# A change to a kernel

A Trainium2 kernel in raw Bass. Each change is traced through the code before it is run; then its result is given, and at the end why.

## The inputs

The reference program's inputs, by name, type and shape:

~~~text
x: float32 [64, 128, 384]
adj: float32 [64, 128, 128]
L0_gnn_Wq: float32 [384, 384]
L0_gnn_Wk: float32 [384, 384]
L0_gnn_Wv: float32 [384, 384]
L0_gnn_bv: float32 [384]
L0_gnn_Wo: float32 [384, 384]
L0_gnn_bo: float32 [384]
L1_gnn_Wl: float32 [2, 384, 384]
L1_gnn_bl: float32 [2, 384]
L1_gnn_Ws: float32 [2, 384, 384]
L1_gnn_bs: float32 [2, 384]
L1_gnn_Wr: float32 [2, 384, 384]
L1_gnn_br: float32 [2, 384]
L1_gnn_ln_w: float32 [2, 384]
L1_gnn_ln_b: float32 [2, 384]
L2_gnn_W_left: float32 [2, 384, 384]
L2_gnn_W_right: float32 [2, 384, 384]
L2_gnn_W_lin: float32 [2, 384, 384]
L2_gnn_b_lin: float32 [2, 384]
L2_gnn_ln_a: float32 [2, 384]
L2_gnn_ln_b: float32 [2, 384]
L3_gnn_Wq: float32 [384, 384]
L3_gnn_bq: float32 [384]
L3_gnn_Wk: float32 [384, 384]
L3_gnn_bk: float32 [384]
L3_gnn_Wv: float32 [384, 384]
L3_gnn_bv: float32 [384]
L3_gnn_beta: float32 []
~~~

## The kernel

This version passes the check below. Parts that the changes do not touch are left out, as marked.

~~~python
from contextlib import ExitStack
import concourse.bass as bass
from concourse import mybir
F32 = mybir.dt.float32
F32R = mybir.dt.float32r
ALU = mybir.AluOpType
ACT = mybir.ActivationFunctionType
AX = mybir.AxisListType
P = 128
D = 384
C = D // P
G = 2
T = G * P
# ... lines 14 to 18 left out
class Signal:
    def __init__(self, sem, per, base):
        self.sem, self.per, self.base = sem, per, base
class Signals:
    START = 32
    def __init__(self, nc, ctx, pairs):
        self.nc, self.ctx, self.pairs = nc, ctx, pairs
        self.count, self.sems, self.open, self.fresh = {}, {}, [], []
    def sem(self, name, start):
        if name not in self.sems:
            self.sems[name] = self.ctx.enter_context(self.nc.semaphore(name))
            self.count[name] = start
            if start:
                self.fresh.append(self.sems[name])
        return self.sems[name]
    def __call__(self, name, per):
        sem = self.sem(name, self.START)
        self.open.append((name, per))
        return Signal(sem, per, self.count[name])
    def once(self, name, n):
# ... lines 39 to 51 stand in the diff
        self.open = []
def at(signal, k, j):
    return signal.base + signal.per * k + j
def dma_at(signal, k, parity):
    return signal.base + signal.per * (k - parity) + 2 * signal.per
class Split:
    def __init__(self, hi, lo):
        self.hi, self.lo = hi, lo
def product(nc, out, left, right, first=True, last=True):
    n = len(left)
    for c in range(n):
        (lh, ll), (rh, rl) = left[c], right[c]
        nc.tensor.matmul(out, lh, rh, start=first and c == 0, stop=False)
        nc.tensor.matmul(out, lh, rl, start=False, stop=False)
        ins = nc.tensor.matmul(out, ll, rh, start=False, stop=last and c == n - 1)
    return ins
def steps(engine, pairs):
    with engine.Fori(0, (pairs - 2) // 2) as i:
        for parity in range(2):
            yield 2 * i + parity, parity, True
    yield pairs - 2, 0, False
def late_steps(engine, pairs):
    with engine.Fori(0, (pairs - 4) // 2) as i:
        yield 2 * i + 1, 1
        yield 2 * i + 2, 0
# ... lines 77 to 122 stand in the diff
        return self.buffer[:, bass.ds(G * (k & (self.SLOTS - 1)), G), :]
    def graph(self, k, g):
        return self.buffer[:, bass.ds(G * (k & (self.SLOTS - 1)) + g, 1), :][:, 0, :]
    def wait_loaded(self, engine, k, parity):
        engine.wait_ge(self.loaded[parity].sem, dma_at(self.loaded[parity], k, parity))
    def load(self, sp, norm, k, parity):
        sp.wait_ge(self.stored[parity].sem, dma_at(self.stored[parity], k - self.SLOTS, parity))
        sp.sem_inc(self.core.unwatched.sem, 1)
        sp.wait_ge(norm.ready.sem, at(norm.ready, k - 1, 0))
# ... lines 132 to 143 stand in the diff
        self.xhat = ctx.enter_context(nc.sbuf_tensor(f"{tag}_xhat", [P, G, D], F32))
        self.stats = ctx.enter_context(nc.sbuf_tensor(f"{tag}_in_stats", [P, G, 6], F32))
        self.moments = ctx.enter_context(nc.sbuf_tensor(f"{tag}_in_moments", [P, G, 2], F32))
        self.log = ctx.enter_context(nc.sbuf_tensor(f"{tag}_in_log", [P, G], F32))
        self.rstd = ctx.enter_context(nc.sbuf_tensor(f"{tag}_in_rstd", [P, G], F32))
        self.stats_done = core.signals("in_stats_done", G)
        self.var_ready = core.signals("in_var_ready", G)
        self.log_done = core.signals("in_log_done", 1)
        self.rstd_ready = core.signals("in_rstd_ready", 1)
        self.ready = core.signals("xhat_ready", G)
    def dve_moments(self, dve, k, parity):
# ... lines 155 to 158 left out
        for g in range(G):
            dve.wait_ge(self.stats_done.sem, at(self.stats_done, k, g + 1))
            dve.sem_inc(self.core.unwatched.sem, 1)
# ... lines 162 to 169 left out
    def dve_xhat(self, dve, k):
        nc = self.nc
        dve.wait_ge(self.rstd_ready.sem, at(self.rstd_ready, k, 1))
# ... lines 173 to 179 stand in the diff
    tag = "l0" if is_first else "l3"
    with ExitStack() as ctx:
        def sb(name, shape, dt=F32):
            return ctx.enter_context(nc.sbuf_tensor(f"{tag}_{name}", shape, dt))
        bv = sb("bv", [P, D])
        consts = [(bv[:, :], core.dram[biases[0]].partition_broadcast(P))]
        if is_first:
            bo = sb("bo", [P, D])
            consts.append((bo[:, :], core.dram[biases[1]].partition_broadcast(P)))
        else:
            bqk_raw = sb("bqk_raw", [P, 2, C])
            bqk = sb("bqk", [P, 2, C])
            beta = sb("beta", [P, 1])
# ... lines 193 to 201 stand in the diff
        kT = sb("kT", [P, 2, C, T])
        v = sb("v", [P, 2, G, HEADS, HP])
# ... lines 204 to 214 left out
        if is_first:
            oT = Split(sb("oT_hi", [P, G, C, P], F32R), sb("oT_lo", [P, G, C, P], F32R))
            xb = sb("xb", [P, G, D])
        SO = ctx.enter_context(nc.psum_tensor(f"{tag}_SO", [P, R, BANK], F32))
        S = SO[:, :, 0:C * P].rearrange("p r (c k) -> p r c k", c=C)
        O = SO[:, :, C * P:C * P + C * HP].rearrange("p r (c e) -> p r c e", c=C)
        back = [ctx.enter_context(nc.psum_tensor(f"{tag}_back{j}", [P, BANK], F32)) for j in range(2)]
        front = [ctx.enter_context(nc.psum_tensor(f"{tag}_front{j}", [P, BANK], F32)) for j in range(2)]
        sig = core.signals
        FI = 4
        BI = 5 if is_first else 3
# ... lines 226 to 243 left out
        ones_set = core.signals.once("ones_set", 1)
        if is_first:
# ... lines 246 to 249 left out
        else:
            x_done = sig("x_done", G)
            bias_step = sig("bias_step", 2)
# ... lines 253 to 259 stand in the diff
            def load_adj(k, parity):
                sp.wait_ge(bias_ready.sem, at(bias_ready, k - 1, 0))
                sp.sem_inc(core.unwatched.sem, 1)
                sp.dma_start(adj[:, parity, :, :],
                             core.dram["adj"][bass.ds(G * k, G), :, :].rearrange("g p d -> p g d")
                             ).then_inc(adj_in[parity].sem, 16)
            def store(k, parity):
                if is_first:
                    for n in OUT:
                        sp.wait_ge(back_free[n % 2].sem, at(back_free[n % 2], k, n // 2 + 1))
                        sp.sem_inc(core.unwatched.sem, 1)
                else:
# ... lines 272 to 289 stand in the diff
                pe.wait_ge(front_free[n % 2].sem, at(front_free[n % 2], k, n // 2))
                return front[n % 2]
# ... lines 292 to 294 left out
            def transpose_h(k):
                pe.wait_ge(norm.ready.sem, at(norm.ready, k, G))
                for n, chunks in enumerate(((0, 1), (2,))):
                    slot = take_front(k, n)
                    for i, c in enumerate(chunks):
                        for g in range(G):
                            ins = nc.tensor.transpose(slot[:, i * T + g * P:i * T + (g + 1) * P],
                                                      norm.xhat[:, g, c * P:(c + 1) * P], core.ident[:, :])
                    ins.then_inc(front_full[n % 2].sem, 1)
            def project(k, which, o_c):
                w, n = weights[which], 2 + 2 * which + o_c // 2
                if o_c == 1:
                    slot = front[n % 2][:, T:2 * T]
                else:
                    if which == 0 and o_c == 0:
# ... lines 310 to 312 left out
                ins = product(nc, slot, [(w.hi[:, c, f], w.lo[:, c, f]) for c in range(C)],
                              [(hT.hi[:, c, :], hT.lo[:, c, :]) for c in range(C)])
                if o_c > 0:
                    ins.then_inc(front_full[n % 2].sem, 1)
            def values(k, g):
# ... lines 318 to 320 left out
                product(nc, slot[:, 0:D], [(hT.hi[:, c, t], hT.lo[:, c, t]) for c in range(C)],
                        [(wv.hi[:, c, :], wv.lo[:, c, :]) for c in range(C)]).then_inc(front_full[n % 2].sem, 1)
# ... lines 323 to 363 left out
            def project_out(k, g):
                wo = weights[3]
                pe.wait_ge(back_free[O_T[g] % 2].sem, at(back_free[O_T[g] % 2], k, O_T[g] // 2 + 1))
                n = OUT[g]
                slot = take_back(k, n)
                product(nc, slot[:, 0:D], [(oT.hi[:, g, c, :], oT.lo[:, g, c, :]) for c in range(C)],
# ... lines 370 to 377 stand in the diff
            scores(0, 0, 0, 0)
            for k, parity, more in steps(pe, NP):
# ... lines 380 to 387 left out
                if is_first:
# ... lines 389 to 440 left out
        def _(act):
            def high_h(k):
                for n, chunks in enumerate(((0, 1), (2,))):
                    act.wait_ge(front_full[n].sem, at(front_full[n], k, 1))
                    src = front[n][:, 0:len(chunks) * T].rearrange("p (c t) -> p c t", t=T)
                    nc.scalar.activation(hT.hi[:, chunks[0]:chunks[-1] + 1, :], src, ACT.Relu).then_inc(hi_ready.sem, 1)
            def copy_qk(k, parity, which, half):
                n = 2 + 2 * which + half
                dst = (qT, kT)[which]
                chunks = ((0, 1), (2,))[half]
                act.wait_ge(front_full[n % 2].sem, at(front_full[n % 2], k, n // 2 + 1))
                if is_first:
                    src = front[n % 2][:, 0:len(chunks) * T].rearrange("p (c t) -> p c t", t=T)
                    ins = nc.scalar.activation(dst[:, parity, chunks[0]:chunks[-1] + 1, :], src, ACT.Copy,
                                               scale=scale if which == 0 else 1.0)
                else:
                    for i, c in enumerate(chunks):
                        ins = nc.scalar.activation(dst[:, parity, c, :], front[n % 2][:, i * T:(i + 1) * T],
                                                   ACT.Identity, bias=bqk[:, which, c:c + 1],
                                                   scale=scale if which == 0 else 1.0)
# ... lines 461 to 467 left out
            def copy_probsT(k, g, c):
                n = PROBS_T[g][c]
                act.wait_ge(back_full[n % 2].sem, at(back_full[n % 2], k, n // 2 + 1))
                nc.scalar.activation(probsT[:, g, c].rearrange("p r k -> p (r k)"), back[n % 2][:, :],
                                     ACT.Copy).then_inc(back_free[n % 2].sem, 1)
            def high_o(k, g):
                n = O_T[g]
# ... lines 475 to 486 stand in the diff
                for half in range(2):
                    copy_qk(0, 0, which, half)
            high_h(1)
            for k, parity, more in steps(act, NP):
# ... lines 491 to 504 left out
                if more:
                    norm.act_rstd(act, k + 2)
                copy_probsT(k, 1, 2)
                if is_first:
                    high_o(k, 0)
                    high_o(k, 1)
                if more:
                    high_h(k + 2)
            k = NP - 1
# ... lines 514 to 522 left out
        def _(dve):
            def low_h(k):
                for n, chunks in enumerate(((0, 1), (2,))):
                    dve.wait_ge(hi_ready.sem, at(hi_ready, k, n + 1))
                    cs = slice(chunks[0], chunks[-1] + 1)
                    src = front[n][:, 0:len(chunks) * T].rearrange("p (c t) -> p c t", t=T)
                    nc.vector.scalar_tensor_tensor(out=hT.lo[:, cs, :], in0=src, scalar=0.0,
                                                   in1=hT.hi[:, cs, :].bitcast(F32), op0=ALU.max,
                                                   op1=ALU.subtract).then_inc(front_free[n].sem, 1)
# ... lines 532 to 555 left out
            def normalise(k, g):
# ... lines 557 to 561 left out
                if is_first:
# ... lines 563 to 571 left out
            def low_o(k, g):
                n = O_T[g]
                dve.wait_ge(oT_hi_ready.sem, at(oT_hi_ready, k, g + 1))
                nc.vector.tensor_tensor(oT.lo[:, g].rearrange("p c t -> p (c t)"), back[n % 2][:, 0:D],
                                        oT.hi[:, g].rearrange("p c t -> p (c t)").bitcast(F32), ALU.subtract
                                        ).then_inc(back_free[n % 2].sem, 1)
            def update_x(k, g):
                xg = x.graph(k, g)
                if is_first:
# ... lines 581 to 585 left out
                else:
                    dve.wait_ge(o_ready.sem, at(o_ready, k, g + 1))
                    nc.vector.tensor_tensor(xg, xg, o[:, g].rearrange("p c r e -> p (c r e)"), ALU.add
# ... lines 589 to 597 stand in the diff
            low_h(1)
            for k, parity, more in steps(dve, NP):
# ... lines 600 to 604 left out
                if is_first:
                    if more:
                        norm.dve_moments(dve, k + 2, parity)
# ... lines 608 to 611 left out
                    if more:
                        norm.dve_xhat(dve, k + 2)
# ... lines 614 to 617 left out
                    if more:
                        low_h(k + 2)
                else:
                    if more:
                        norm.dve_moments(dve, k + 2, parity)
# ... lines 623 to 642 left out
            if is_first:
                low_o(k, 1)
            update_x(k, 1)
        @block.gpsimd
        def _(pool):
            def add_bo(k, parity):
                x.wait_loaded(pool, k, parity)
                for g in range(G):
                    n = OUT[g]
                    pool.wait_ge(back_free[n % 2].sem, at(back_free[n % 2], k - 1, n // 2 + 1))
                    nc.gpsimd.tensor_tensor(xb[:, g, :], x.graph(k, g), bo[:, :],
                                            ALU.add).then_inc(xb_ready.sem, 1)
            def make_bias(k, parity):
                wait_in(pool, adj_in, k, parity)
                pool.wait_ge(s_taken.sem, at(s_taken, k - 1, 0))
                pool.sem_inc(core.unwatched.sem, 1)
                if is_first:
                    nc.gpsimd.tensor_scalar(bias[:, parity], adj[:, parity], 2.0, 0.0, ALU.mult, ALU.add
                                            ).then_inc(bias_ready.sem, 1)
                    return
                nc.gpsimd.tensor_scalar(bias[:, parity], adj[:, parity], 0.0, -9e15, ALU.is_le, ALU.mult
                                        ).then_inc(bias_step.sem, 1)
                nc.gpsimd.tensor_scalar(adj[:, parity], adj[:, parity], beta[:, 0:1], 0.0, ALU.mult, ALU.add
                                        ).then_inc(bias_step.sem, 1)
                pool.wait_ge(bias_step.sem, at(bias_step, k, 2))
# ... lines 668 to 673 stand in the diff
                if is_first:
                    add_bo(k, parity)
            if is_first:
                add_bo(NP - 1, 1)
    sig.end_phase()
class Stage:
    def __init__(self, nc, core, ctx, kind, index, weights, biases, norm):
        self.nc, self.core, self.kind, self.index, self.norm = nc, core, kind, index, norm
        self.weights, self.biases = weights, biases
        tag = f"{'first' if index == 0 else 'second'}"
        self.name = f"l{kind}_{tag}"
        sig = lambda n, per: core.signals(f"{tag}_{n}", per)
        def sb(name, shape, dt=F32):
            return ctx.enter_context(nc.sbuf_tensor(f"{self.name}_{name}", shape, dt))
        self.hT_f = sb("hT", [P, C, T])
        self.hT = Split(sb("hT_hi", [P, C, T], F32R), sb("hT_lo", [P, C, T], F32R))
# ... lines 690 to 726 left out
        self.ctx = ps("ctx")
# ... lines 728 to 766 left out
    def h_copied(self, engine, k):
        for slot in range(2):
            engine.wait_ge(self.free[slot].sem, at(self.free[slot], k, 1))
    def adj_loaded(self, engine, k, parity):
        engine.wait_ge(self.adj_in[parity].sem, dma_at(self.adj_in[parity], k, parity))
    def load_adj(self, sp, k, parity):
        sp.wait_ge(self.E_ready.sem, at(self.E_ready, k - 1, 0))
        sp.sem_inc(self.core.unwatched.sem, 1)
        sp.dma_start(self.adj[:, parity, :, :],
                     self.core.dram["adj"][bass.ds(G * k, G), :, :].rearrange("g p d -> p g d")
                     ).then_inc(self.adj_in[parity].sem, 16)
        if self.kind == 2:
            sp.dma_start(self.adjT[:, parity, :, :],
                         self.core.dram["adjT"][bass.ds(G * k, G), :, :].rearrange("g p d -> p g d")
                         ).then_inc(self.adj_in[parity].sem, 16)
    def pe_transpose_h(self, pe, k):
        nc = self.nc
        src, ready = self.source
# ... lines 785 to 792 left out
    def pe_linear(self, pe, k, w, g, n):
        slot = self.take(pe, k, n)
        t = slice(g * P, (g + 1) * P)
        product(self.nc, slot[:, 0:D], [(self.hT.hi[:, c, t], self.hT.lo[:, c, t]) for c in range(C)],
                [(w.hi[:, c, :], w.lo[:, c, :]) for c in range(C)]).then_inc(self.full[n % 2].sem, 1)
# ... lines 798 to 863 left out
    def act_h(self, act, k):
        nc = self.nc
        for n, chunks in enumerate(((0, 1), (2,))):
            act.wait_ge(self.full[n].sem, at(self.full[n], k, 1))
            for i, c in enumerate(chunks):
                src = self.ring[n][:, i * T:(i + 1) * T]
# ... lines 870 to 876 left out
        nc.scalar.activation(self.hT.hi[:, :, :], self.hT_f[:, :, :], ACT.Copy).then_inc(self.hi_ready.sem, 1)
# ... lines 878 to 892 left out
    def act_messages(self, act, k, side, half):
# ... lines 894 to 896 left out
        nc.scalar.activation(self.mT[:, side, chunks[0]:chunks[-1] + 1, :],
                             self.ring[n % 2][:, 0:len(chunks) * T].rearrange("p (c t) -> p c t", t=T),
                             ACT.Copy).then_inc(self.free[n % 2].sem, 1)
# ... lines 900 to 916 left out
    def dve_low_h(self, dve, k):
        dve.wait_ge(self.hi_ready.sem, at(self.hi_ready, k, 1))
        self.nc.vector.tensor_tensor(self.hT.lo[:, :, :], self.hT_f[:, :, :], self.hT.hi[:, :, :].bitcast(F32),
                                     ALU.subtract).then_inc(self.lo_ready.sem, 1)
# ... lines 921 to 949 left out
    def dve_side(self, dve, k, g, i):
        n = 2 + 3 * g + i
        dve.wait_ge(self.full[n % 2].sem, at(self.full[n % 2], k, n // 2 + 1))
        self.nc.vector.tensor_tensor((self.left, self.right)[i][:, g, :], self.ring[n % 2][:, 0:D],
                                     self.biases[i][:, :], ALU.add).then_inc(self.free[n % 2].sem, 1)
    def dve_triangles(self, dve, k):
        nc = self.nc
        dve.wait_ge(self.ET_full.sem, at(self.ET_full, k, 1))
        src = self.U[:, T:2 * T].rearrange("p (g i) -> p g i", g=G)[:, :, None, :].to_broadcast([P, G, 2, P])
        mask = self.core.triangles[:, None, :, :].to_broadcast([P, G, 2, P])
        nc.vector.tensor_tensor(self.ET[:, :, :, :], src, mask, ALU.mult).then_inc(self.ET_ready.sem, 1)
# ... lines 961 to 981 left out
    def dve_context(self, dve, k, g):
# ... lines 983 to 999 left out
        dve.sem_inc(self.core.unwatched.sem, 1)
        nc.vector.bn_aggr(self.moments[:, g, :], self.stats[:, g, :]).then_inc(self.var_ready.sem, 1)
    def dve_normalise(self, dve, k):
# ... lines 1003 to 1011 left out
        for g in range(G):
            nc.vector.tensor_scalar(self.t[:, g, :], self.c[:, g, :], self.moments[:, g, 0:1], self.rstd[:, g:g + 1],
                                    ALU.subtract, ALU.mult).then_inc(self.t_ready.sem, 1)
    def pool_self(self, pool, k):
        nc = self.nc
        pool.wait_ge(self.diag_ready.sem, at(self.diag_ready, k, 1))
        pool.sem_inc(self.core.unwatched.sem, 1)
# ... lines 1019 to 1027 left out
    def pool_w(self, pool, k, parity):
# ... lines 1029 to 1031 left out
        pool.sem_inc(self.core.unwatched.sem, 1)
        nc.gpsimd.affine_select(out=self.w[:, parity, :, 0, :], in_=self.adjT[:, parity], compare_op=ALU.is_ge, fill=0.0,
                                base=0, pattern=[[0, G], [-1, P]], channel_multiplier=1
                                ).then_inc(self.w_ready.sem, 1)
        nc.gpsimd.affine_select(out=self.w[:, parity, :, 1, :], in_=self.adj[:, parity], compare_op=ALU.is_gt, fill=0.0,
                                base=0, pattern=[[0, G], [1, P]], channel_multiplier=-1
                                ).then_inc(self.w_ready.sem, 1)
    def pool_final(self, pool, k):
# ... lines 1040 to 1042 left out
        x = self.x.pair(k)
# ... lines 1044 to 1049 left out
        pool.sem_inc(self.core.unwatched.sem, 1)
        nc.gpsimd.tensor_scalar(self.t[:, :, :], self.t[:, :, :], 0.0, 0.0, ALU.max, ALU.add
                                ).then_inc(self.final_link.sem, 1)
        pool.wait_ge(self.final_link.sem, at(self.final_link, k, 3))
# ... lines 1054 to 1060 stand in the diff
            return ctx.enter_context(nc.sbuf_tensor(f"g{kind}_{name}", shape, dt))
        biases = [[sb(b.format(j), [P, D]) for b in bias_names] for j in range(2)]
        gammaT, betaT = sb("gammaT", [P, C]), sb("betaT", [P, C])
        gamma, beta = sb("gamma", [P, D]), sb("beta", [P, D])
        dram = core.dram
        consts = [(biases[j][i][:, :], dram[b.format(j)].partition_broadcast(P))
                  for j in range(2) for i, b in enumerate(bias_names)]
# ... lines 1068 to 1075 stand in the diff
        A.source = (norm.xhat, norm.ready)
# ... lines 1077 to 1092 stand in the diff
                x.store(sp, k, parity)
            def load(k, parity):
                A.load_adj(sp, k, parity)
                x.load(sp, norm, k, parity)
                B.load_adj(sp, k, parity)
            load(2, 0)
# ... lines 1099 to 1107 stand in the diff
                if kind == 1:
                    S.pe_linears(pe, k, 0, (0, 1, 2))
# ... lines 1110 to 1112 left out
                else:
# ... lines 1114 to 1116 left out
                    S.pe_linear(pe, k, S.weights[2], 0, 6)
                    S.pe_scores(pe, k)
                    S.pe_linear(pe, k, S.weights[2], 1, 7)
            def start(S, k):
                S.pe_transpose_h(pe, k)
# ... lines 1122 to 1133 stand in the diff
                    A.pe_linears(pe, k + 1, 0, (0, 1, 2))
                    B.pe_gram(pe, k)
                    A.pe_linears(pe, k + 1, 1, (0,))
# ... lines 1137 to 1152 left out
                else:
# ... lines 1154 to 1157 left out
                    A.pe_linear(pe, k + 1, A.weights[2], 0, 6)
# ... lines 1159 to 1163 left out
                    A.pe_linear(pe, k + 1, A.weights[2], 1, 7)
# ... lines 1165 to 1169 left out
                    B.pe_linear(pe, k, B.weights[2], 0, 6)
                    B.pe_linear(pe, k, B.weights[2], 1, 7)
# ... lines 1172 to 1175 left out
            start(B, NP - 1)
            solo(B, NP - 1)
            B.pe_context(pe, NP - 1, 0)
            B.pe_context(pe, NP - 1, 1)
        @block.scalar
        def _(act):
# ... lines 1182 to 1189 left out
                    S.act_exp_u(act, k)
            def start(S, k):
# ... lines 1192 to 1201 stand in the diff
                A.act_exps(act, k + 1)
                B.act_h(act, k)
# ... lines 1204 to 1206 left out
                if more:
                    norm.act_rstd(act, k + 2)
# ... lines 1209 to 1214 left out
            def body_2(k, more, late):
# ... lines 1216 to 1223 left out
                if more:
                    norm.act_rstd(act, k + 2)
# ... lines 1226 to 1237 left out
            else:
# ... lines 1239 to 1241 left out
                body_2(NP - 2, False, True)
                B.act_rstd(act, NP - 2)
            start(B, NP - 1)
            solo(B, NP - 1)
            B.act_rstd(act, NP - 1)
        @block.vector
        def _(dve):
# ... lines 1249 to 1260 left out
            def start(S, k):
                S.dve_low_h(dve, k)
                if kind == 1:
                    S.dve_shift(dve, k)
                    S.dve_side(dve, k, 0, 0)
            if kind == 2:
                for S in (A, B):
# ... lines 1268 to 1278 stand in the diff
            A.dve_context(dve, 0, 1)
            A.dve_normalise(dve, 0)
            if kind == 1:
                A.dve_side(dve, 1, 0, 0)
            def body_1(k, parity, more):
# ... lines 1284 to 1287 left out
                if more:
                    norm.dve_moments(dve, k + 2, parity)
# ... lines 1290 to 1293 left out
                if more:
                    norm.dve_xhat(dve, k + 2)
# ... lines 1296 to 1311 left out
            def body_2(k, parity, more, late):
# ... lines 1313 to 1320 left out
                if more:
                    norm.dve_xhat(dve, k + 2)
# ... lines 1323 to 1334 left out
            if kind == 1:
                for k, parity, more in steps(dve, NP):
                    body_1(k, parity, more)
            else:
                body_2(0, 0, True, False)
                for k, parity in late_steps(dve, NP):
                    body_2(k, parity, True, True)
                body_2(NP - 2, 0, False, True)
                B.dve_normalise(dve, NP - 2)
            start(B, NP - 1)
            solo(B, NP - 1, 1)
            B.dve_context(dve, NP - 1, 0)
            B.dve_context(dve, NP - 1, 1)
# ... lines 1348 to 1353 stand in the diff
                A.pool_w(pool, 0, 0)
                A.pool_w(pool, 1, 1)
                B.pool_w(pool, 0, 0)
            for k, parity, more in steps(pool, NP):
                if kind == 1:
                    A.pool_self(pool, k + 1)
                    B.pool_self(pool, k)
                else:
                    if more:
                        A.pool_w(pool, k + 2, parity)
                    B.pool_w(pool, k + 1, 1 - parity)
                B.pool_final(pool, k)
            if kind == 1:
                B.pool_self(pool, NP - 1)
            B.pool_final(pool, NP - 1)
    core.signals.end_phase()
def graph_layers_kernel(nc, dram, graphs, phases=(0, 1, 2, 3)):
    core = Core()
    core.dram, core.pairs = dram, graphs // G
    with ExitStack() as ctx:
        def sb(name, shape, dt=F32):
            return ctx.enter_context(nc.sbuf_tensor(name, shape, dt))
        core.signals = Signals(nc, ctx, core.pairs)
        core.unwatched = core.signals.once("unwatched", 0)
        dram["x_mid"] = nc.dram_tensor("x_mid", [graphs, P, D], F32, kind="Internal").ap()
        core.ident = sb("ident", [P, P])
        core.triangles = sb("triangles", [P, 2, P])
# ... lines 1381 to 1388 stand in the diff
                nc.gpsimd.memset(core.triangles[:, :, :], 1.0).then_inc(filled.sem, 1)
                nc.gpsimd.memset(core.ln_eps[:, :], LN_EPS)
                nc.gpsimd.memset(core.eps_l1[:, :], 1e-12)
                nc.gpsimd.memset(core.eps_l2[:, :], 1e-18)
                pool.wait_ge(filled.sem, filled.base + 2)
                nc.gpsimd.affine_select(out=core.ident[:, :], in_=core.ident[:, :], compare_op=ALU.not_equal, fill=1.0,
                                        base=0, pattern=[[-1, P]], channel_multiplier=1).then_inc(filled.sem, 1)
                nc.gpsimd.affine_select(out=core.triangles[:, 0, :], in_=core.triangles[:, 0, :],
                                        compare_op=ALU.is_gt, fill=0.0, base=0, pattern=[[-1, P]],
                                        channel_multiplier=1).then_inc(filled.sem, 1)
                nc.gpsimd.affine_select(out=core.triangles[:, 1, :], in_=core.triangles[:, 1, :],
                                        compare_op=ALU.is_gt, fill=0.0, base=0, pattern=[[1, P]],
                                        channel_multiplier=-1).then_inc(filled.sem, 1)
            @block.scalar
# ... lines 1403 to 1415 stand in the diff
        return np.ascontiguousarray(w.reshape(C, P, D).transpose(1, 0, 2))
    def column(b):
# ... lines 1418 to 1422 left out
    out["l0_bv"], out["l0_bo"] = a["L0_gnn_bv"], a["L0_gnn_bo"]
# ... lines 1424 to 1435 left out
    out["l3_bq"], out["l3_bk"] = column(a["L3_gnn_bq"]), column(a["L3_gnn_bk"])
    out["l3_bv"], out["l3_beta"] = a["L3_gnn_bv"], a["L3_gnn_beta"].reshape(1)
    return {n: np.ascontiguousarray(v) for n, v in out.items()}
def kernel(**inputs):
# ... lines 1440 to 1443 left out
    dram = {n: nc.dram_tensor(f"in_{n}", a.shape, F32, kind="ExternalInput").ap() for n, a in arrays.items()}
    dram["out"] = nc.dram_tensor("out", arrays["x"].shape, F32, kind="ExternalOutput").ap()
# ... lines 1446 to 1448 left out
~~~

## The check

Each version is built for the chip and then run in the instruction-level simulator with its race detector on. The run must end, and the outputs must be finite and agree with the reference within bounds. A version can fail by a data race, a semaphore race, a deadlock, NaN or inf, wrong values, a read of memory that it has not written, or a refusal by the build. The simulator fills memory that was never written with NaN and refuses most reads of bytes that still belong to an earlier tile.

## Change 1, to the kernel above

~~~diff
--- before.py
+++ after.py
@@ -39,13 +39,10 @@
         sem = self.sem(name, 0)
         self.count[name] += n
         return Signal(sem, 0, self.count[name] - n)
-    def raise_fresh(self):
-        nc, fresh, self.fresh = self.nc, self.fresh, []
-        with nc.Block() as block:
-            @block.sync
-            def _(sp):
-                for sem in fresh:
-                    sp.sem_inc(sem, self.START)
+    def raise_fresh(self, sp):
+        for sem in self.fresh:
+            sp.sem_inc(sem, self.START)
+        self.fresh = []
     def end_phase(self):
         for name, per in self.open:
             self.count[name] += per * self.pairs
@@ -77,46 +74,61 @@
     yield pairs - 3, 1
 class Core:
     pass
-def load_weights(nc, core, ctx, names, consts):
-    splits = []
-    for name in names:
-        hi = ctx.enter_context(nc.sbuf_tensor(f"{name}_hi", [P, C, D], F32R))
-        lo = ctx.enter_context(nc.sbuf_tensor(f"{name}_lo", [P, C, D], F32R))
-        splits.append(Split(hi, lo))
-    sig = core.signals
-    with ExitStack() as staging:
-        raw = [staging.enter_context(nc.sbuf_tensor(f"{n}_raw", [P, C, D], F32)) for n in names]
-        consts_in = core.signals.once("consts_in", 16 * len(consts))
-        weight_in = [core.signals.once(f"weight{j}_in", 16) for j in range(len(names))]
-        hi_done = core.signals.once("weight_hi_done", len(names))
-        lo_done = core.signals.once("weight_lo_done", len(names))
-        block = staging.enter_context(nc.Block())
-        @block.sync
-        def _(sp):
-            for j, name in enumerate(names):
-                sp.dma_start(raw[j][:, :, :], core.dram[name]).then_inc(weight_in[j].sem, 16)
-            for dst, src in consts:
-                sp.dma_start(dst, src).then_inc(consts_in.sem, 16)
-            sp.wait_ge(consts_in.sem, consts_in.base + 16 * len(consts))
-        @block.scalar
-        def _(act):
-            for j in range(len(names)):
-                act.wait_ge(weight_in[j].sem, weight_in[j].base + 16)
-                nc.scalar.activation(splits[j].hi[:, :, :], raw[j][:, :, :], ACT.Copy).then_inc(hi_done.sem, 1)
-        @block.vector
-        def _(dve):
-            for j in range(len(names)):
-                dve.wait_ge(hi_done.sem, hi_done.base + j + 1)
-                nc.vector.tensor_tensor(splits[j].lo[:, :, :], raw[j][:, :, :],
-                                        splits[j].hi[:, :, :].bitcast(F32), ALU.subtract).then_inc(lo_done.sem, 1)
-    return splits
-def chunk(ap, c):
-    return ap[:, c, :]
+class Weights:
+    MOST = 6
+    NAMES = [["l0_wq", "l0_wk", "l0_wv", "l0_wo"],
+             ["l1_wl0", "l1_wr0", "l1_ws0", "l1_wl1", "l1_wr1", "l1_ws1"],
+             ["l2_left0", "l2_right0", "l2_lin0", "l2_left1", "l2_right1", "l2_lin1"],
+             ["l3_wq", "l3_wk", "l3_wv"]]
+    def __init__(self, nc, core, ctx, phases):
+        self.nc, self.core, self.phases = nc, core, phases
+        self.raw = [ctx.enter_context(nc.sbuf_tensor(f"weight{j}_raw", [P, C, D], F32)) for j in range(self.MOST)]
+        self.all_arrived = [core.signals.once(f"weight{j}_in", 0) for j in range(self.MOST)]
+        self.hi_done = core.signals.once("weight_hi_done", 0)
+        self.lo_done = core.signals.once("weight_lo_done", 0)
+    def begin_phase(self, ctx, phase):
+        self.names = self.NAMES[phase]
+        self.arrived = [self.core.signals.once(f"weight{j}_in", 16) for j in range(len(self.names))]
+        self.hi_done = self.core.signals.once("weight_hi_done", len(self.names))
+        self.lo_done = self.core.signals.once("weight_lo_done", len(self.names))
+        part = lambda name: ctx.enter_context(self.nc.sbuf_tensor(name, [P, C, D], F32R))
+        self.parts = [Split(part(f"{n}_hi"), part(f"{n}_lo")) for n in self.names]
+        later = [p for p in self.phases if p > phase]
+        self.next = self.NAMES[later[0]] if later else []
+        return self.parts
+    def load(self, sp, names):
+        for j, name in enumerate(names):
+            sp.dma_start(self.raw[j][:, :, :], self.core.dram[name]).then_inc(self.all_arrived[j].sem, 16)
+    def load_next(self, sp):
+        if self.next:
+            sp.wait_ge(self.lo_done.sem, self.lo_done.base + len(self.names))
+            self.load(sp, self.next)
+    def act_high(self, act, first, last):
+        for j in range(first, last):
+            act.wait_ge(self.arrived[j].sem, self.arrived[j].base + 16)
+            self.nc.scalar.activation(self.parts[j].hi[:, :, :], self.raw[j][:, :, :], ACT.Copy
+                                      ).then_inc(self.hi_done.sem, 1)
+    def dve_low(self, dve, first, last):
+        for j in range(first, last):
+            dve.wait_ge(self.hi_done.sem, self.hi_done.base + j + 1)
+            self.nc.vector.tensor_tensor(self.parts[j].lo[:, :, :], self.raw[j][:, :, :],
+                                         self.parts[j].hi[:, :, :].bitcast(F32), ALU.subtract
+                                         ).then_inc(self.lo_done.sem, 1)
+    def wait_split(self, pe, n):
+        pe.wait_ge(self.lo_done.sem, self.lo_done.base + n)
+class Constants:
+    def __init__(self, core, copies):
+        self.copies = copies
+        self.arrived = core.signals.once("constants_in", 16 * len(copies))
+    def load(self, sp):
+        for dst, src in self.copies:
+            sp.dma_start(dst, src).then_inc(self.arrived.sem, 16)
+    def wait(self, engine):
+        engine.wait_ge(self.arrived.sem, self.arrived.base + 16 * len(self.copies))
 class Residual:
     SLOTS = 4
-    def __init__(self, nc, core, ctx, tag, src, dst):
-        self.nc, self.core, self.src, self.dst = nc, core, src, dst
-        self.buffer = ctx.enter_context(nc.sbuf_tensor(f"{tag}_x", [P, self.SLOTS * G, D], F32))
+    def __init__(self, nc, core, src, dst):
+        self.nc, self.core, self.src, self.dst, self.buffer = nc, core, src, dst, core.x_places
         self.loaded = [core.signals(f"x_loaded{j}", 8) for j in range(2)]
         self.stored = [core.signals(f"x_stored{j}", 8) for j in range(2)]
     def pair(self, k):
@@ -132,12 +144,30 @@
         sp.sem_inc(self.core.unwatched.sem, 1)
         sp.dma_start(self.pair(k), self.src[bass.ds(G * k, G), :, :].rearrange("g p d -> p g d")
                      ).then_inc(self.loaded[parity].sem, 16)
+    def start(self, sp, norm):
+        if not self.core.x_ahead:
+            for k in range(2):
+                self.load(sp, norm, k, k)
     def store(self, sp, k, parity):
         sp.dma_start(self.dst[bass.ds(G * k, G), :, :].rearrange("g p d -> p g d"), self.pair(k)
                      ).then_inc(self.stored[parity].sem, 16)
-    def wait_stored(self, sp):
-        for s in self.stored:
-            sp.wait_ge(s.sem, s.base + s.per * self.core.pairs)
+    def finish(self, sp, store):
+        pairs = self.core.pairs
+        ahead = self.core.x_ahead = bool(self.core.weights.next)
+        def load_ahead(j):
+            sp.wait_ge(self.stored[j].sem, self.stored[j].base + self.stored[j].per * (pairs - 2))
+            sp.dma_start(self.pair(j), self.core.dram["x_mid"][G * j:G * j + G].rearrange("g p d -> p g d")
+                         ).then_inc(self.loaded[j].sem, 16)
+        store(pairs - 3, 1)
+        if ahead:
+            load_ahead(0)
+        store(pairs - 2, 0)
+        if ahead:
+            load_ahead(1)
+        store(pairs - 1, 1)
+        if not ahead:
+            for s in self.stored:
+                sp.wait_ge(s.sem, s.base + s.per * pairs)
 class InputNorm:
     def __init__(self, nc, core, ctx, tag, x):
         self.nc, self.core, self.x = nc, core, x
@@ -173,7 +203,7 @@
         for g in range(G):
             nc.vector.tensor_scalar(self.xhat[:, g, :], self.x.graph(k, g), self.moments[:, g, 0:1],
                                     self.rstd[:, g:g + 1], ALU.subtract, ALU.mult).then_inc(self.ready.sem, 1)
-def attention_phase(nc, core, names, biases, is_first):
+def attention_phase(nc, core, biases, is_first):
     NP = core.pairs
     HP = HD + 1
     scale = D ** -0.5 if is_first else HD ** -0.5
@@ -193,9 +223,10 @@
             consts.append((bqk_raw[:, 0, :], core.dram[biases[1]]))
             consts.append((bqk_raw[:, 1, :], core.dram[biases[2]]))
             consts.append((beta[:, :], core.dram[biases[3]].partition_broadcast(P)))
-        weights = load_weights(nc, core, ctx, names, consts)
+        constants = Constants(core, consts)
+        weights = core.weights.begin_phase(ctx, 0 if is_first else 3)
         wq, wk, wv = weights[:3]
-        x = Residual(nc, core, ctx, tag, core.dram["x" if is_first else "x_mid"], core.dram["x_mid" if is_first else "out"])
+        x = Residual(nc, core, core.dram["x" if is_first else "x_mid"], core.dram["x_mid" if is_first else "out"])
         norm = InputNorm(nc, core, ctx, tag, x)
         hT = Split(sb("hT_hi", [P, C, T], F32R), sb("hT_lo", [P, C, T], F32R))
         qT = sb("qT", [P, 2, C, T])
@@ -253,7 +284,6 @@
             bqk_set = core.signals.once("bqk_set", 1)
         def wait_in(engine, signals, k, parity):
             engine.wait_ge(signals[parity].sem, dma_at(signals[parity], k, parity))
-        core.signals.raise_fresh()
         block = ctx.enter_context(nc.Block())
         @block.sync
         def _(sp):
@@ -272,18 +302,19 @@
                     sp.wait_ge(x_done.sem, at(x_done, k, G))
                     sp.sem_inc(core.unwatched.sem, 1)
                 x.store(sp, k, parity)
+            core.signals.raise_fresh(sp)
+            x.start(sp, norm)
             for k in range(2):
-                x.load(sp, norm, k, k)
                 load_adj(k, k)
+            constants.load(sp)
+            core.weights.load_next(sp)
             x.load(sp, norm, 2, 0)
             load_adj(2, 0)
             for k, parity in late_steps(sp, NP):
                 x.load(sp, norm, k + 2, parity)
                 load_adj(k + 2, parity)
                 store(k - 1, 1 - parity)
-            for k in range(NP - 3, NP):
-                store(k, k % 2)
-            x.wait_stored(sp)
+            x.finish(sp, store)
         @block.tensor
         def _(pe):
             def take_front(k, n):
@@ -370,8 +401,10 @@
                         [(wo.hi[:, c, :], wo.lo[:, c, :]) for c in range(C)]).then_inc(back_full[n % 2].sem, 1)
             transpose_h(0)
             for which in range(2):
+                core.weights.wait_split(pe, which + 1)
                 for c in range(C):
                     project(0, which, c)
+            core.weights.wait_split(pe, len(weights))
             values(0, 0)
             values(0, 1)
             transpose_h(1)
@@ -475,12 +508,15 @@
                 act.wait_ge(back_full[n % 2].sem, at(back_full[n % 2], k, n // 2 + 1))
                 nc.scalar.activation(oT.hi[:, g].rearrange("p c t -> p (c t)"), back[n % 2][:, 0:D],
                                      ACT.Copy).then_inc(oT_hi_ready.sem, 1)
+            core.weights.act_high(act, 0, 1)
             norm.act_rstd(act, 0)
+            core.weights.act_high(act, 1, 2)
+            high_h(0)
+            core.weights.act_high(act, 2, len(weights))
             if not is_first:
+                constants.wait(act)
                 nc.scalar.activation(bqk[:, 0, :], bqk_raw[:, 0, :], ACT.Copy, scale=scale)
                 nc.scalar.activation(bqk[:, 1, :], bqk_raw[:, 1, :], ACT.Copy).then_inc(bqk_set.sem, 1)
-            high_h(0)
-            if not is_first:
                 act.wait_ge(bqk_set.sem, bqk_set.base + 1)
             norm.act_rstd(act, 1)
             for which in range(2):
@@ -589,9 +625,12 @@
                                             ).then_inc(x_done.sem, 1)
             norm.dve_moments(dve, 0, 0)
             norm.dve_xhat(dve, 0)
+            core.weights.dve_low(dve, 0, 1)
+            low_h(0)
+            core.weights.dve_low(dve, 1, len(weights))
             norm.dve_moments(dve, 1, 1)
-            low_h(0)
             norm.dve_xhat(dve, 1)
+            constants.wait(dve)
             dve.wait_ge(ones_set.sem, ones_set.base + 1)
             take_values(0, 0, 0)
             take_values(0, 0, 1)
@@ -668,6 +707,7 @@
                 nc.gpsimd.tensor_tensor(bias[:, parity], bias[:, parity], adj[:, parity], ALU.add
                                         ).then_inc(bias_ready.sem, 1)
             nc.gpsimd.memset(v[:, :, :, :, HD:HP], 1.0).then_inc(ones_set.sem, 1)
+            constants.wait(pool)
             make_bias(0, 0)
             for k, parity, more in steps(pool, NP):
                 make_bias(k + 1, 1 - parity)
@@ -1054,7 +1094,6 @@
         nc.gpsimd.tensor_tensor(x, x, self.t[:, :, :], ALU.add).then_inc(self.final_done.sem, 1)
 def graph_phase(nc, core, kind):
     NP = core.pairs
-    names = {1: ["l1_wl{}", "l1_wr{}", "l1_ws{}"], 2: ["l2_left{}", "l2_right{}", "l2_lin{}"]}[kind]
     bias_names = {1: ["l1_bl{}", "l1_br{}", "l1_bs{}"], 2: ["l2_b{}"]}[kind]
     with ExitStack() as ctx:
         def sb(name, shape, dt=F32):
@@ -1068,8 +1107,9 @@
         consts += [(gammaT[:, :], dram[f"l{kind}_gammaT"]), (betaT[:, :], dram[f"l{kind}_betaT"]),
                    (gamma[:, :], dram[f"l{kind}_gamma"].partition_broadcast(P)),
                    (beta[:, :], dram[f"l{kind}_beta"].partition_broadcast(P))]
-        weights = load_weights(nc, core, ctx, [n.format(j) for j in range(2) for n in names], consts)
-        x = Residual(nc, core, ctx, f"l{kind}", dram["x_mid"], dram["x_mid"])
+        constants = Constants(core, consts)
+        weights = core.weights.begin_phase(ctx, kind)
+        x = Residual(nc, core, dram["x_mid"], dram["x_mid"])
         norm = InputNorm(nc, core, ctx, f"l{kind}", x)
         A = Stage(nc, core, ctx, kind, 0, weights[:3], biases[0], norm)
         B = Stage(nc, core, ctx, kind, 1, weights[3:], biases[1], norm)
@@ -1077,16 +1117,17 @@
         B.source = (A.t, A.t_ready)
         B.x = x
         B.gammaT, B.betaT, B.gamma, B.beta = gammaT, betaT, gamma, beta
-        core.signals.raise_fresh()
         block = ctx.enter_context(nc.Block())
         @block.sync
         def _(sp):
-            for k in range(2):
-                x.load(sp, norm, k, k)
-            for k in range(2):
-                A.load_adj(sp, k, k)
+            core.signals.raise_fresh(sp)
+            x.start(sp, norm)
+            A.load_adj(sp, 0, 0)
+            constants.load(sp)
+            A.load_adj(sp, 1, 1)
             for k in range(2):
                 B.load_adj(sp, k, k)
+            core.weights.load_next(sp)
             def store(k, parity):
                 sp.wait_ge(B.final_done.sem, at(B.final_done, k, 1))
                 sp.sem_inc(core.unwatched.sem, 1)
@@ -1099,9 +1140,7 @@
             for k, parity in late_steps(sp, NP):
                 load(k + 2, parity)
                 store(k - 1, 1 - parity)
-            for k in range(NP - 3, NP):
-                store(k, k % 2)
-            x.wait_stored(sp)
+            x.finish(sp, store)
         @block.tensor
         def _(pe):
             def solo(S, k):
@@ -1122,12 +1161,15 @@
                 if kind == 1:
                     S.pe_gram(pe, k)
                 else:
+                    core.weights.wait_split(pe, 1 if S is A else 6)
                     S.pe_messages(pe, k, 0, 0)
             start(A, 0)
+            core.weights.wait_split(pe, 3)
             solo(A, 0)
             A.pe_context(pe, 0, 0)
             start(A, 1)
             A.pe_context(pe, 0, 1)
+            core.weights.wait_split(pe, 6)
             for k, parity, more in steps(pe, NP):
                 if kind == 1:
                     B.pe_transpose_h(pe, k)
@@ -1192,10 +1234,14 @@
                 S.act_h(act, k)
                 if kind == 2:
                     S.act_messages(act, k, 0, 0)
+            core.weights.act_high(act, 0, 1)
             norm.act_rstd(act, 0)
+            core.weights.act_high(act, 1, 3)
             start(A, 0)
             norm.act_rstd(act, 1)
             solo(A, 0)
+            core.weights.act_high(act, 3, 6)
+            constants.wait(act)
             start(A, 1)
             A.act_rstd(act, 0)
             def body_1(k, more):
@@ -1268,11 +1314,14 @@
                     nc.vector.memset(S.lin[:, :, D:D + 1], 1.0)
             norm.dve_moments(dve, 0, 0)
             norm.dve_xhat(dve, 0)
+            core.weights.dve_low(dve, 0, 3)
             norm.dve_moments(dve, 1, 1)
+            constants.wait(dve)
             start(A, 0)
             norm.dve_xhat(dve, 1)
             solo(A, 0, 0)
             A.dve_context(dve, 0, 0)
+            core.weights.dve_low(dve, 3, 6)
             A.dve_low_h(dve, 1)
             if kind == 1:
                 A.dve_shift(dve, 1)
@@ -1348,6 +1397,7 @@
             B.dve_normalise(dve, NP - 1)
         @block.gpsimd
         def _(pool):
+            constants.wait(pool)
             if kind == 1:
                 A.pool_self(pool, 0)
             else:
@@ -1381,8 +1431,14 @@
         core.ln_eps = sb("ln_eps", [P, 1])
         core.eps_l1 = sb("eps_l1", [P, 1])
         core.eps_l2 = sb("eps_l2", [P, 1])
+        core.x_places = sb("x", [P, Residual.SLOTS * G, D])
+        core.x_ahead = False
+        core.weights = Weights(nc, core, ctx, phases)
         filled = core.signals.once("constants_filled", 5)
         with nc.Block() as block:
+            @block.sync
+            def _(sp):
+                core.weights.load(sp, Weights.NAMES[phases[0]])
             @block.gpsimd
             def _(pool):
                 nc.gpsimd.memset(core.ident[:, :], 0.0).then_inc(filled.sem, 1)
@@ -1403,13 +1459,13 @@
             def _(act):
                 nc.scalar.preload_act_table_set("natural_log_exp_and_others")
         if 0 in phases:
-            attention_phase(nc, core, ["l0_wq", "l0_wk", "l0_wv", "l0_wo"], ["l0_bv", "l0_bo"], True)
+            attention_phase(nc, core, ["l0_bv", "l0_bo"], True)
         if 1 in phases:
             graph_phase(nc, core, 1)
         if 2 in phases:
             graph_phase(nc, core, 2)
         if 3 in phases:
-            attention_phase(nc, core, ["l3_wq", "l3_wk", "l3_wv"], ["l3_bv", "l3_bq", "l3_bk", "l3_beta"], False)
+            attention_phase(nc, core, ["l3_bv", "l3_bq", "l3_bk", "l3_beta"], False)
 def layout(inputs):
     import numpy as np
     def chunks(w):
~~~

### Trace

1. The diff in order.
 - `raise_fresh(sp)`: the +32 on fresh semaphores moves from its own block into each phase's SP stream.
 - `Weights` replaces `load_weights`: six lasting `raw` buffers, semaphores `weight{j}_in`, `weight_hi_done`, `weight_lo_done`. `chunk` is deleted.
 - `Constants`: one semaphore, `constants_in`.
 - `Residual`: the shared `core.x_places`; `start` and `finish` with `load_ahead` replace `wait_stored`.
 - Attention phase: SP prologue, PE `wait_split`, ACT and DVE prologues reordered, Pool waits for constants.
 - Graph phase: the same on all five engines.
 - Kernel top: `x_places`, `x_ahead`, `Weights`, and an SP stream that loads the first weights.

2. Weight counts. `__init__` calls `once(..., 0)`, so the bases start at 0. Phase 0 takes `arrived[0..3]` base 0; the setup block adds 16 each; ACT waits for 16. `load_next` waits `lo_done >= 0+4`, then loads six: semaphores 0..3 go to 32, 4 and 5 to 16. Phase 1 bases are 16 and 0, so its waits are 32 and 16. Its `lo_done` base is 4, waits 5 to 10. Phase 2: `lo_done` base 10, arrivals base 32 (0..3) and 16 (4, 5). Phase 3 loads three names. All agree.

3. Can `load_next` overwrite `raw` while it is read? DVE reads `raw[j]` after `hi_done >= base+j+1`, so ACT's read is over, and `lo_done` rises on DVE's completion. The full count covers both readers, and also ACT's arrival waits before the next +16. PE reads `hi` behind `lo_done`, which follows `hi_done`. Closed.

4. Constants. Readers: Pool waits before `make_bias`, `add_bo` and the graph work; attention ACT waits before reading `bqk_raw`; DVE waits before `take_values` and, in the graph phase, before `start(A, 0)`. Graph ACT runs `start(A, 0)` and `solo(A, 0)` before its wait. Does `A.act_h` read `gammaT`? Those attributes are assigned only on B, and B's ACT work comes later. The `[P, D]` biases that `dve_side` reads are added by DVE. Lines 870 to 876 and 878 to 892 are left out; nothing printed gives A's early ACT work a constant to read.

5. Attention prologue, for a cycle. ACT: high 0, rstd 0, high 1, `high_h(0)`, high 2.., constants, rstd 1, `copy_qk`. DVE: moments 0, xhat 0, low 0, `low_h(0)`, low 1.., moments 1, xhat 1. ACT's rstd 1 needs DVE's moments 1, which need only ACT's earlier `hi_done`. PE's second `wait_split` needs low 1, which does not wait on PE. SP's `load_next` waits for `lo_done` after the two x loads, two adj loads and all constants are issued. `bqk_set` is still awaited before `copy_qk`. No cycle.

6. Graph prologue. DVE reaches `dve_low(3, 6)` after `A.dve_context(dve, 0, 0)`. That needs PE's solo, which needs `wait_split(3)`, met by `dve_low(0, 3)` earlier. ACT's `act_high(3, 6)` follows its `solo(A, 0)` and needs only DMAs sent in the preceding phase. SP sits in `load_next`, but `adj` 0 and 1 for A and B and the constants are already issued. B's linears stand behind `wait_split(6)`; kind 2's `start` waits for 1 with A and 6 with B. No cycle.

7. `load_ahead`, with NP = 8. Slots are `k & 3`. `load_ahead(0)` writes slot 0, last held by k=4; it waits `stored[0] >= base+48`, three stores k=0,2,4. `load_ahead(1)` writes slot 1, last held by k=5; `base+48` on `stored[1]` is k=1,3,5. Both cover the slot. The DRAM rows it reads, pairs 0 and 1, were stored first and are in that full count. With NP = 6 slot 0 would belong to k=4, not yet stored; this holds only where NP is a multiple of 4.

8. The next phase without `wait_stored`: `load(2)` waits `base + 8*(-2) + 16 = base` on `stored[0]`, that is every parity-0 store of the phase before; `load(3)` likewise on `stored[1]`. A middle trip, `load(4)`, waits `base+16`, this phase's store 0. So pairs 2 and up are read from `x_mid` only after landing. The last phase has `next == []` and still waits for all stores.

9. `loaded[j]` shared by two DMAs? The Trainium skill's page on DMA (why a DMA increments by 16) warns that a later DMA's partial increments can meet an earlier one's wait. For `load_ahead(0)` the earlier load is k=6. SP has passed `store(5)`'s wait, downstream of DVE work issued after `dve_moments(6)`, which waited for that load in full. For `load_ahead(1)`, `store(6)` follows `dve_moments(7)`. Phase 0's Pool may reach its wait on `loaded` later, but the threshold was already met by the right load. The next phase's first wait is old base + 64 + 16, exactly one more load. Closed.

10. The raise inside the block. In phase 0 DVE waits on `loaded`, whose DMA follows the raise on SP, and PE and Pool hang off DVE or `constants_in`: all behind the raise. In phase 1 `loaded` may already be met before the raise, so can ACT or PE increment a fresh semaphore before its +32? PE first waits `free >= 32`, and that needs a raise; a +1 on `full` or `hi_ready` may still be unordered with theirs. Any wait for 33 needs both amounts, and waits of 30 to 32 cannot be met by ones alone, so no wait passes early. DVE has passed `constants.wait`, behind all raises, before it waits for `hi_ready`. The creation order of `full` and `free` is left out. Values are safe; the detector's opinion is a residual risk.

11. Space. Lasting `raw` adds 6*4608 = 27648 bytes per partition to the phases. x was already 12288 there. Many stage buffers are left out, so the total cannot be formed. No printed line calls `chunk`. The new calls are DMAs from SP, a Copy on ACT and a subtraction on DVE, all SBUF operands as before.

12. Weighing. Nothing printed fails on every schedule. The riskiest new access is `load_ahead` into slots 0 and 1 across the phase boundary, closed by its wait on `stored[j]` for `pairs - 2` where NP is a multiple of 4. Behind it stand the unordered raises in phase 1 and the unseen space total. The forecast is a pass.

Verdict before the run: it passes the check (chance of passing: 68 in 100).

### Result

The version passed the check.

## Why change 1 passed

A near version failed with a semaphore race:

~~~text
SemaphoreRace: SP (I-331) waits for semaphore $113 x_stored0 >= 272, which can be met by SP (I-314) (incremented it to 272) and also by SP (I-324) (incremented it to 288): on hardware the wait may pass after either.
~~~

From that version to this one:

~~~diff
--- before.py
+++ after.py
@@ -152,14 +152,20 @@
         sp.dma_start(self.dst[bass.ds(G * k, G), :, :].rearrange("g p d -> p g d"), self.pair(k)
                      ).then_inc(self.stored[parity].sem, 16)
-    def finish(self, sp):
+    def finish(self, sp, store):
         pairs = self.core.pairs
-        self.core.x_ahead = bool(self.core.weights.next)
-        for j in range(2):
-            s = self.stored[j]
-            if self.core.x_ahead:
-                sp.wait_ge(s.sem, s.base + s.per * (pairs - 2))
-                sp.dma_start(self.pair(j), self.core.dram["x_mid"][G * j:G * j + G].rearrange("g p d -> p g d")
-                             ).then_inc(self.loaded[j].sem, 16)
-            else:
+        ahead = self.core.x_ahead = bool(self.core.weights.next)
+        def load_ahead(j):
+            sp.wait_ge(self.stored[j].sem, self.stored[j].base + self.stored[j].per * (pairs - 2))
+            sp.dma_start(self.pair(j), self.core.dram["x_mid"][G * j:G * j + G].rearrange("g p d -> p g d")
+                         ).then_inc(self.loaded[j].sem, 16)
+        store(pairs - 3, 1)
+        if ahead:
+            load_ahead(0)
+        store(pairs - 2, 0)
+        if ahead:
+            load_ahead(1)
+        store(pairs - 1, 1)
+        if not ahead:
+            for s in self.stored:
                 sp.wait_ge(s.sem, s.base + s.per * pairs)
 class InputNorm:
@@ -309,7 +315,5 @@
                 load_adj(k + 2, parity)
                 store(k - 1, 1 - parity)
-            for k in range(NP - 3, NP):
-                store(k, k % 2)
-            x.finish(sp)
+            x.finish(sp, store)
         @block.tensor
         def _(pe):
@@ -1137,7 +1141,5 @@
                 load(k + 2, parity)
                 store(k - 1, 1 - parity)
-            for k in range(NP - 3, NP):
-                store(k, k % 2)
-            x.finish(sp)
+            x.finish(sp, store)
         @block.tensor
         def _(pe):
~~~

The weakest place is `load_ahead`, whose wait expects `base + per * (pairs - 2)`. Two things must hold. The last user of the slot must be stored, and any later store on that semaphore must be ordered after the wait or after the stores that the wait counts.

In `finish`, `load_ahead(0)` stands before `store(pairs - 2, 0)`. The parity-0 stores issued so far number `(pairs - 2) / 2`, and 16 each gives exactly the threshold. `load_ahead(1)` follows `store(pairs - 3, 1)` and precedes `store(pairs - 1, 1)`, so parity 1 counts the same way.

The near version issued all three last stores and then called `x.finish(sp)`. Its message shows `x_stored0 >= 272` met by one SP increment to 272 and by another to 288. The 16 between them is one store; likely they are `store(pairs - 4, 0)` and `store(pairs - 2, 0)`.

The rule comes from the message. The Trainium skill's DMA page gives the mechanism: engines finish independently, so a later DMA's partial increments can fill an earlier one's count. The wait could then pass with pair `pairs - 4`, which holds slot 0, not fully read out.

The trace in hindsight. The forecast was right. Step 7 decided it: it tied the threshold to the last slot users, but it did not ask whether a later store could meet that wait, so the order inside `finish` went unargued.

Step 2 is false in "Its `lo_done` base is 4, waits 5 to 10": phase 1's waits on `lo_done` are 7 and 10; 5 to 10 are DVE's waits on `hi_done`. Step 5 is false where it says that DVE's moments 1 need only ACT's `hi_done` and that low 1 "does not wait on PE": DVE issues `low_h(0)` before both, and that waits for `hi_ready` from ACT's `high_h(0)`, which waits for PE's `transpose_h(0)`. The conclusion stands, because `transpose_h(0)` precedes both `wait_split` calls on PE and `high_h(0)` precedes rstd 1 on ACT.

The pass settles step 10's detector doubt and step 11's space. If the base starts at 32, 288 gives 32 pairs in phase 0 or 16 in phase 1, both multiples of 4, which meets step 7's condition. Steps 4, 9, 10 and 11 rested partly on left-out lines.

To carry over. When a wait for an intermediate DMA count is added to a stream, list every DMA on that semaphore already issued at that point. The threshold should equal the full total of those that the wait counts, with any other DMA's increment ordered after the wait or after the counted increments.
